# A change to a kernel

A Trainium2 kernel in raw Bass. Each change is traced through the code before it is run; then its result is given, and at the end why.

## The inputs

From the reference program:

~~~python
kernel_name = 'mk_gnn_ffn_d1_gnn_r32_45f451'
~~~

The reference program's inputs, by name, type and shape:

~~~text
x: float32 [3125, 256]
src: int32 [50000]
dst: int32 [50000]
edge_weight: float32 [50000]
L0_gnn_W1: float32 [256, 256]
L0_gnn_b1: float32 [256]
L0_gnn_W2: float32 [256, 256]
L0_gnn_b2: float32 [256]
L0_gnn_eps: float32 [1]
L0_gnn_offset: float32 [256]
L0_gnn_scale: float32 [256]
L0_ffn_Wr: float32 [256, 8]
L0_ffn_br: float32 [8]
L0_ffn_ln_g: float32 [8, 256]
L0_ffn_ln_b: float32 [8, 256]
L0_ffn_W1: float32 [8, 256, 1024]
L0_ffn_b1: float32 [8, 1024]
L0_ffn_W2: float32 [8, 1024, 256]
L0_ffn_b2: float32 [8, 256]
~~~

## The kernel

This version passes the check below. Parts that the changes do not touch are left out, as marked.

~~~python
from contextlib import ExitStack
import numpy as np
import concourse.bass as bass
from concourse import mybir
ALU = mybir.AluOpType
ACT = mybir.ActivationFunctionType
AX_X = mybir.AxisListType.X
F32 = mybir.dt.float32
F16 = mybir.dt.float16
BF16 = mybir.dt.bfloat16
I32 = mybir.dt.int32
U32 = mybir.dt.uint32
U8 = mybir.dt.uint8
P = 128
def moe_gnn_program(nc, x, src, dst, edge_weight, gW1, gb1, gW2, gb2, geps, goffset, gscale,
                    Wr, br, ln_g, ln_b, W1, b1, W2, b2, sum_d):
    N, D = x.shape
    E = src.shape[0]
    NE, _, H = W1.shape
    KC, HC = D // P, H // P
    NT = (N + P - 1) // P
    LAST = N - (NT - 1) * P
    NB = NT
    EC = (E + P - 1) // P
    EFULL = E // P
    EREST = E - EFULL * P
    CH = (80, 104, 104, EC - 288)
    NCH = len(CH)
    HB = 8
    T0 = [sum(CH[:c]) for c in range(NCH)]
    SN = [-(-(C + NB - 1) // HB) * HB for C in CH]
    SB = [sum(SN[:c]) for c in range(NCH)]
    STEPS = sum(SN)
    CMAX = max(CH) + max(CH) % 2
    assert max(SN) <= P and all(t % HB == 0 for t in T0)
    RG = 20
    RING = 32
    LEAD = 2 * HB
    SWB = 3
    LAG = 5
    SR = 2 * HB
    PACK = 4
    KOFF = (NT // 2 + 1) * P
    BIG = float(1 << 20)
    SHIFT = 14
    LOW = 11
    XSCALE = 1024.0
    KTOP = 2
    LN_EPS, GNN_EPS = 1e-5, 1e-10
    RC = KTOP * NT
    FT = (N * KTOP + NE * (P - 1)) // P
    XR = 4
    FT += -FT % XR
    WSCALE = 32.0
    WE = 2 * KC * H
    assert WE == 2 * HC * D
    LATE = (4, 5, 6, 0, 1, 2, 7, 3)
    G = 5
    assert NT % G == 0
    xl_d = nc.dram_tensor("xl_d", (N, 2 * D), F16, kind="Internal").ap()
    xn_d = nc.dram_tensor("xn_d", (N + P, D), F32, kind="Internal").ap()
    biasrow_d = nc.dram_tensor("biasrow_d", (3, D), BF16, kind="Internal").ap()
    with ExitStack() as ctx:
        def sb(name, shape, dt):
            return ctx.enter_context(nc.sbuf_tensor(name, shape, dt))
        def sem(name):
            return ctx.enter_context(nc.semaphore(name))
        bank = [ctx.enter_context(nc.psum_tensor(f"bank{i}", [P, 512], F32)) for i in range(8)]
        Wall = sb("Wall", [P, 2 * NE * WE], F16)
        RA = sb("RA", [P, (NT + 1) * D], F32)
        RB = sb("RB", [P, NT * D], F32)
# ... lines 72 to 74 left out
        def f32view(t, at, n):
            return t[:, 2 * at:2 * (at + n)].bitcast(F32)
        Wbytes = Wall[:, :].bitcast(U8)
        def weights(at, const, n):
            return Wbytes[:, bass.ds(at + 2 * const, 2 * n)].bitcast(F16)
        def w2_part(e, a, part):
            pieces = Wall[:, W2BASE + e * WE + a * 2 * H:W2BASE + e * WE + (a + 1) * 2 * H]
            return pieces.rearrange("p (c two d) -> p c two d", two=2, d=D)[:, :, part, :]
# ... lines 83 to 94 left out
        gb2_rows = f32view(Wall, at, D // 2).bitcast(BF16)[0:3, :]
# ... lines 96 to 118 left out
        PAY = 4
# ... lines 120 to 143 left out
        tile_hot = [f32view(Wall, at + k * P, P) for k in range(2, 4)]
# ... lines 145 to 147 left out
        after = f32view(Wall, at, P).bitcast(F16)[0:NB, :]
        at += P
        row_t = f32view(Wall, at, P)[0:1, :]
# ... lines 151 to 173 left out
        SWF = SWB * HB * P
        TABF = STEPS + STEPS // PACK
        REPF = P
        XEARLY = (NT * D - SWF - TABF - REPF) // D
# ... lines 178 to 194 left out
        def w2_staged(g, a):
            return late_stages[late_stage(g)][:, a * H:(a + 1) * H].rearrange("p (c d) -> p c d", d=D)
# ... lines 197 to 199 left out
        ones = sb("ones", [P, P], F32)
# ... lines 201 to 212 left out
        small = sb("small", [P, 4 * P], F32)
        exp_tab = sb("exp_tab", [1, FT // XR], I32)
        exp_row = sb("exp_row", [1, FT + XR + FT // XR], F32)
        biasT = sb("biasT", [P, P], F32)
        b1T = sb("b1T", [P, NE * HC], F32)
        gb2raw = sb("gb2raw", [P, KC], F32)
        gb2parts = sb("gb2parts", [P, 3, KC], BF16)
        b2_tab = stage[:, 0:NE * D]
        spare = sb("spare", [P, 1], F32)
        slot_tok = sb("slot_tok", [P, FT], I32)
        slot_gate = sb("slot_gate", [P, FT], F32)
        eps1 = sb("eps1", [P, 1], F32)
        Wr_sb = sb("Wr_sb", [P, KC, NE], F32)
        br_bc = sb("br_bc", [P, NE], F32)
        lnt = sb("lnt", [P, 4, NT], F32)
        rstd = sb("rstd", [P, NT], F32)
        nmr = sb("nmr", [P, NT], F32)
        mean1 = sb("mean1", [P, NT], F32)
        warm = sb("warm", [P, 1], F32)
        ends = sb("ends", [P, 1], F32)
        stats = small[:, 0:NT * 6].rearrange("p (t s) -> p t s", s=6)
        at = NT * 6
        cnt, cprev, first = (small[:, at + 32 * k:at + 32 * (k + 1)] for k in range(3))
        at += 96
        room_i, room_f = small[:, at:at + 33].bitcast(I32), small[:, at + 34:at + 67]
        at += 68
        past = small[0:32, at:at + P].bitcast(F16)
        assert at + P <= 4 * P
        rows_in = stage[:, 0:P]
        e_key, e_idx = (stage[:, (k + 1) * 400:(k + 1) * 400 + EC].bitcast(I32) for k in range(2))
        ew = stage[:, 1200:1200 + EC]
        rt = gbuf[:, :, :].rearrange("p a d -> p (a d)")
        def rslice(k, n):
            return rt[:, 200 * k:200 * k + n]
        lg = rslice(0, NT * NE).rearrange("p (t e) -> p t e", e=NE)
        eq = rslice(1, NT * NE).rearrange("p (t e) -> p t e", e=NE)
        cand = rslice(2, NT * NE).rearrange("p (t e) -> p t e", e=NE)
        topv = rslice(3, 2 * NT).rearrange("p (k t) -> p k t", k=2)
        topi = rslice(4, 2 * NT).rearrange("p (k t) -> p k t", k=2)
        r_ok = rslice(5, NT)
        r_e = rslice(6, NT)
        gate = rt[:, 900:900 + 2 * NT].rearrange("p (k t) -> p k t", k=2)
        r_oh = rt[:, 1400:1400 + NE * RC // 2].bitcast(F16)
        r_cum = rt[:, 1600:1600 + NE * RC // 2].bitcast(F16)
        r_pos = rt[:, 0:NE * RC]
        r_posf = rslice(2, RC)
        pos_hi, pos_lo, node_no = (rt[:, 450 + 50 * k:450 + 50 * k + RC] for k in range(3))
        pos_n = rslice(3, RC).bitcast(I32)
        slot_lo = RB[:, :].rearrange("p (c n) -> p c n", n=P)
        slot_hi = RA[:, 0:RC * 2 * FT].rearrange("p (c k n) -> p c k n", k=2, n=FT)
        SCH = RC // 5
# ... lines 264 to 312 left out
        xl_stored = sem("xl_stored")
        spare_zeroed = sem("spare_zeroed")
        counts_ready = sem("counts_ready")
        counts_mm = sem("counts_mm")
        ends_mm = sem("ends_mm")
        room_ready = sem("room_ready")
        past_ready = sem("past_ready")
        table_mm = sem("table_mm")
        bias_mm = sem("bias_mm")
        payload_set = sem("payload_set")
        steps_built = sem("steps_built")
        lanes_built = sem("lanes_built")
        words_built = sem("words_built")
        sort_mm = sem("sort_mm")
        recs_taken = sem("recs_taken")
        gathered = [sem(f"gathered{j}") for j in range(RING)]
        sw_built = sem("sw_built")
        agg_mm = sem("agg_mm")
        agg_added = sem("agg_added")
        staged = [sem(f"staged{k}") for k in range(2)]
        staged_late = [staged[0], sem("staged_late")]
        w_hi = sem("w_hi")
        w_done = sem("w_done")
        b1_mm = sem("b1_mm")
        mlp_in = sem("mlp_in")
        t_mm = sem("t_mm")
        t_out = sem("t_out")
        h1_mm = sem("h1_mm")
        h1_out = sem("h1_out")
        h2_mm = sem("h2_mm")
        h2_relu = sem("h2_relu")
# ... lines 344 to 360 left out
        gb2_in = sem("gb2_in")
        gb2_ready = sem("gb2_ready")
# ... lines 363 to 377 left out
        FULL = (NT - 1) * P
        STORES = 16 * 2 * (NT // G + 1)
        def agg_out(n):
            return bank[1 + n // 2 % 3][:, n % 2 * D:(n % 2 + 1) * D]
        def by_act(t):
            return t >= NT - 2 * G and t % 2 == 1
        def normalised(engine, t):
            n = sum(by_act(k) for k in range(t + 1))
            engine.wait_ge(norm_out, t + 1 - n)
            if n:
                engine.wait_ge(norm_act, n)
        DEEP = NT // 2 // 4 * 4
        def turned_in(t):
            if t < DEEP + 2:
                return t % 2, t - 2
            return t % 4, t - 4
        def groups(c):
            return (CH[c] + RG - 1) // RG
        def group_cols(c, k):
            return range(k * RG, min((k + 1) * RG, CH[c]))
        def sort_tick(c, k):
            return 1 + k * (CH[c] - 22) // CH[c + 1]
        def records_tick(c):
            return sort_tick(c, CH[c + 1] - 1) + 3
        def rank_ticks(c):
            n, whole = groups(c), CH[c - 2] if c > 1 else CH[0] - HB + 5
            gap = 3 if whole > 60 else 2
            m = gap * n
            names = ("total", "start", "base", "ends", "codes", "row", "spread", "place", "table", "take")
            ticks = (2, 4, 6, 9, 12, 15, 16, 18, 20, 23) if whole > 60 else (2, 3, 4, 5, 6, 7, 8, 9, 10, 11)
            at = dict(gap=gap, **{name: m + tick for name, tick in zip(names, ticks)})
            every = (whole - 6 - at["take"]) // n
            at.update(every=every, words=at["take"] + every * (n - 1) + 2)
            assert at["words"] <= whole - 3 and at["take"] - at["place"] <= 2 * every
            return at
        def part_of(i, first, every, n):
            k, off = divmod(i - first, every)
            return k if off == 0 and 0 <= k < n else None
        CONV = [(e, a) for e in range(NE) for a in range(2)]
        CONV_LOAD = {e: e + e // (NE - 1) for e in range(NE)}
        CONV_AT = {6 + 6 * j: j for j in range(len(CONV))}
        assert max(CONV_AT) < CH[-1]
        def late_stage(g):
            return g % 2 if g < NE - 2 else 0
        def late_staged(g):
            n = sum(late_stage(j) == late_stage(g) for j in range(g + 1))
            return n if late_stage(g) else n + sum(load % 2 == 0 for load in CONV_LOAD.values())
        late_tick = lambda j: 8 + 16 * j // 13
        LATE_AT = {late_tick(j): j for j in range(2 * (len(LATE) - 1))}
        def late_load_tick(g):
            last = [j for j in range(g) if late_stage(j) == late_stage(g)]
            return late_tick(2 * last[-1] + 1) + 1 if last else 0
        @block.sync
        def _(sp):
            sp.wait_ge(const_done, 1)
            for a, t in ((src, e_key), (dst, e_idx), (edge_weight, ew)):
                sp.dma_start(t[:, 0:EFULL], a[0:EFULL * P].rearrange("(p c) -> p c", c=EFULL)).then_inc(edges_in, 16)
            for a, t in ((src, e_key), (dst, e_idx), (edge_weight, ew)):
                sp.dma_start(t[0:EREST, EFULL:EC], a[EFULL * P:E].rearrange("(p c) -> p c", c=1)).then_inc(edges_in, 16)
            sp.wait_ge(const_done, 2)
            for g in range(NT // G):
                full = G - 1 if g == NT // G - 1 else G
                at = g * G * P
                sp.dma_start(x_in[:, G * g:G * g + full, :], x[at:at + full * P, :].rearrange("(t p) d -> p t d", p=P)
# ... lines 442 to 450 left out
            sp.dma_start(br_bc[:, :], br.partition_broadcast(P)).then_inc(small_in, 16)
            sp.dma_start(gb2raw[:, :], gb2.rearrange("(p c) -> p c", p=P)).then_inc(gb2_in, 16)
            for g in range(NT // G):
                sp.wait_ge(xl_done, G * (g + 1))
                full = G - 1 if g == NT // G - 1 else G
                at = g * G * P
                sp.dma_start(xl_d[at:at + full * P, :].rearrange("(t p) d -> p t d", p=P), x_parts[:, G * g:G * g + full, :]
                             ).then_inc(xl_stored, 16)
            sp.dma_start(xl_d[FULL:N, :], x_parts[0:LAST, NT - 1, :]).then_inc(xl_stored, 16)
            zrow = zero_h[:, :].bitcast(F32)
            for rows in (xn_d, sum_d):
                for h in range(KC):
                    sp.dma_start(rows[N:N + P, h * P:(h + 1) * P], zrow).then_inc(spare_zeroed, 16)
            sp.wait_ge(xl_stored, 16 * (NT // G + 1))
            sp.wait_ge(acc_set, NT // G)
            sp.dma_start(gw1, gW1.rearrange("(c p) n -> p c n", p=P)).then_inc(mlp_in, 16)
            sp.dma_start(gw2, gW2.rearrange("(c p) n -> p c n", p=P)).then_inc(mlp_in, 16)
            sp.dma_start(gsc_bc, gscale.partition_broadcast(P)).then_inc(mlp_in, 16)
            sp.dma_start(gof_bc, goffset.partition_broadcast(P)).then_inc(mlp_in, 16)
            sp.dma_start(x1[:, 0:XEARLY, :], x[0:XEARLY * P, :].rearrange("(t p) d -> p t d", p=P)).then_inc(x_early, 16)
            sp.wait_ge(gb2_ready, 1)
            sp.dma_start(biasrow_d.rearrange("k (p c) -> p k c", p=P), gb2parts[:, :, :]).then_inc(gb2_in, 16)
            sp.wait_ge(gb2_in, 32)
            sp.dma_start(gb2_rows, biasrow_d).then_inc(mlp_in, 16)
            sp.wait_ge(payload_set, 1)
            sp.wait_ge(bias_mm, 2)
            def load_w1(e, n):
                sp.dma_start(stages[n % 2].rearrange("p (c h) -> p c h", c=KC),
                             W1[e, :, :].rearrange("(c p) h -> p c h", p=P)).then_inc(staged[n % 2], 16)
            def load_w2(g):
                before = [j for j in range(g) if late_stage(j) == late_stage(g)]
                if late_stage(g) and not before:
                    sp.wait_ge(agg_added, STEPS)
                else:
                    sp.wait_ge(w_done, len(CONV) + (2 * (before[-1] + 1) if before else 0))
                sp.dma_start(late_stages[late_stage(g)].rearrange("p (c d) -> p c d", c=HC),
                             W2[LATE[g], :, :].rearrange("(c p) d -> p c d", p=P)).then_inc(staged_late[late_stage(g)], 16)
            for e, n in CONV_LOAD.items():
                if n == 1:
                    sp.wait_ge(recs_taken, NCH)
                if e >= 2:
                    sp.wait_ge(w_done, 2 * (e - 1) if e < NE - 1 else 2 * e)
                load_w1(e, n)
            load_w2(0)
            sp.wait_ge(x1_cleared, 1)
            sp.dma_start(x1[:, XEARLY:NT - 1, :], x[XEARLY * P:FULL, :].rearrange("(t p) d -> p t d", p=P)).then_inc(x_late, 16)
            sp.dma_start(x1[0:LAST, NT - 1, :], x[FULL:N, :]).then_inc(x_late, 16)
            def store_rows(g, rows, dst_d, ready):
                if ready is norm_out:
                    normalised(sp, G * (g + 1) - 1)
                else:
                    sp.wait_ge(ready, G * (g + 1))
                last = g == NT // G - 1
                full = G - 1 if last else G
                at = g * G * P
                sp.dma_start(dst_d[at:at + full * P, :].rearrange("(t p) d -> p t d", p=P),
                             rows[:, G * g:G * g + full, :]).then_inc(rows_stored, 16)
                if last:
                    sp.dma_start(dst_d[FULL:N, :], rows[0:LAST, NT - 1, :]).then_inc(rows_stored, 16)
            for n in range(NT + 3 * G):
                for g in range(1, len(LATE)):
                    if n == late_load_tick(g):
                        load_w2(g)
                if n >= 2 * G - 1 and (n + 1) % G == 0 and (n + 1) // G - 2 < NT // G:
                    store_rows((n + 1) // G - 2, x1, sum_d, x1_done)
                if n >= 2 * G + 2 and (n - 2) % G == 0 and (n - 2) // G - 2 < NT // G:
                    store_rows((n - 2) // G - 2, xn, xn_d, norm_out)
            sp.wait_ge(w_done, len(CONV) + 2 * len(LATE))
# ... lines 519 to 522 left out
        def _(pool):
            steps = [0]
            def link(ins):
                steps[0] += 1
                ins.then_inc(pool_step, 1)
                pool.wait_ge(pool_step, steps[0])
# ... lines 529 to 570 left out
            link(pool.tensor_copy(rep, iota_i[:, 0:2 * P].rearrange("p (n c) -> p n c", c=2)))
            pool.memset(lane_h[:, EC:], 0.0)
            link(pool.memset(step_h[:, EC:], 0.0))
            pool.nop().then_inc(const_done, 1)
            link(pool.tensor_copy(own_rep, own_h.rearrange("p (b a) -> p b a", a=1).to_broadcast([N2, NB, RG])))
            link(pool.tensor_copy(blk_rep, iota_h[:, 0:NB].rearrange("p (b a) -> p b a", a=1).to_broadcast([P, NB, RG])))
            pool.nop().then_inc(const_done, 1)
            for n in range(NT + 1):
                if n < NT:
                    pool.wait_ge(hi_rows, n + 1)
                    pool.tensor_scalar(x_in[:, n, :], x_in[:, n, :], rstd[:, n:n + 1], nmr[:, n:n + 1], ALU.mult, ALU.add
                                       ).then_inc(xl_rows, 1)
                if n:
                    pool.wait_ge(xl_rows, n)
                    pool.tensor_tensor(x_parts[:, n - 1, D:2 * D], x_in[:, n - 1, :], x_parts[:, n - 1, 0:D], ALU.subtract
                                       ).then_inc(xl_done, 1)
            pool.memset(RA[:, :], 0.0).then_inc(acc_zeroed, 1)
            pool.wait_ge(xl_stored, 16 * (NT // G + 1))
            for c in range(NCH):
                pool.wait_ge(recs_taken, c + 1)
                for t in range(T0[c], T0[c] + CH[c]):
                    if t >= RING:
                        of = max(k for k in range(NCH) if T0[k] <= t - RING)
                        k = t - RING - T0[of]
                        pool.wait_ge(agg_mm, SB[of] + (SN[of] if k == CH[of] - 1 else k + NB))
                    pool.indirect_dma_start(
                        out=ring[:, t % RING * 2 * D:(t % RING + 1) * 2 * D], out_offset=None, in_=xl_d,
                        in_offset=bass.IndirectOffsetOnAxis(ap=rec_i[:, t:t + 1].bitcast(U32), axis=0),
                    ).then_inc(gathered[t % RING], 16)
            def shift(g):
                rows = x1[:, G * g:G * (g + 1), :]
                pool.tensor_tensor(rows, rows, gof_bc.rearrange("p (a d) -> p a d", a=1).to_broadcast([P, G, D]),
                                   ALU.add).then_inc(x_shift, 1)
            pool.wait_ge(mlp_in, 80)
            pool.wait_ge(x_early, 16)
            pool.wait_ge(agg_added, STEPS)
            for t in range(NT):
                pool.tensor_tensor(acc[:, t, :], acc[:, t, :], acc_odd[:, t * D:(t + 1) * D], ALU.add).then_inc(acc_sum, 1)
                if t >= 2 * G - 1 and (t + 1) % G == 0:
                    g = (t + 1) // G - 2
                    if g == XEARLY // G:
# ... lines 612 to 627 left out
            def node_rows(t):
                return bass.IndirectOffsetOnAxis(ap=slot_tok[:, t:t + 1].bitcast(U32), axis=0)
            def gather(t):
                pool.indirect_dma_start(out=xs[t % XR], out_offset=None, in_=xn_d, in_offset=node_rows(t)
                                        ).then_inc(xs_in[t % XR], 16)
# ... lines 633 to 647 left out
        def _(pe):
# ... lines 649 to 656 left out
            def column_counts(c, k):
                pe.wait_ge(oh_built, sum(groups(j) for j in range(c)) + k + 1)
                for t in group_cols(c, k):
                    m = mm(ranks[0:NB, t:t + 1], e_oh[c % 2][:, :, t], one_h[:, 0:1], start=True, stop=True)
                m.then_inc(col_counts, 1)
            def starts_of_blocks(c):
                pe.wait_ge(totals_ready, c + 1)
                mm(ranks[0:NB, 160:161], above[0:NB, 0:NB], incl[:, CH[c] - 1:CH[c]], start=True, stop=True).then_inc(block_starts, 1)
            def ends_of_pairs(c):
                pe.wait_ge(pairs_ready, c + 1)
                mm(ranks[0:NB, 164:165], upto[0:NB, 0:NB], pairs_n, start=True, stop=True).then_inc(pair_ends, 1)
            def row_of_codes(c):
                pe.wait_ge(codes_ready, c + 1)
                mm(ranks[0:1, 192:192 + SN[c]], down_h, sel[:, 0:SN[c]], start=True, stop=True)
                mm(ranks[0:1, 320:320 + SN[c]], delta_h, sel[:, 0:SN[c]], start=True, stop=True)
                mm(ranks[0:SN[c], 450:451], sel[:, 0:SN[c]], delta_h, start=True, stop=True).then_inc(code_row, 1)
            def places(c, k):
                n = sum(groups(j) for j in range(c)) + k
                cols = group_cols(c, k)
                w = len(cols) * NB
                pe.wait_ge(spread_built, n + 1)
                if n >= 2:
                    pe.wait_ge(place_taken, n - 1)
                o = bank[4 + n % 2][:, 0:w].rearrange("p (b t) -> p b t", b=NB)
                mm(o, above_big[:, :], e_oh[c % 2][:, :, cols[0]:cols[-1] + 1], start=True, stop=False)
                mm(o, unit_h, spread_d[n % 3][:, :, 0:len(cols)], start=False, stop=True).then_inc(place_mm, 1)
            def rank_part(c, i):
                at = rank_ticks(c)
# ... lines 685 to 695 left out
                    places(c, k)
            def sort_step(c, k):
                n, s = T0[c] + k, (T0[c] + k) % SR
                if n % HB == 0:
                    pe.wait_ge(lanes_built, n // HB + 1)
                pe.wait_ge(words_built, n + 1)
                if c and k == 0:
                    pe.wait_ge(idx_out, c)
                mm(bank[0][:, 0:PAY * SN[c]], lo_hot[:, n // HB % 2, n % HB // 2, :, n % 2],
                   hi_word[:, s, 0:2 * SN[c]].bitcast(F16), start=k == 0, stop=k == CH[c] - 1).then_inc(sort_mm, 1)
            def turn_indices(c):
                pe.wait_ge(idx_out, c + 1)
                nc.tensor.transpose(misc[0:SN[c], 0:P], idx_s[:, 0:SN[c]], ident[:, :]).then_inc(idx_turned, 1)
            def indices_by_tile(c):
                pe.wait_ge(idx_back, c + 1)
                mm(misc[:, P:P + CH[c]], idx_t[0:SN[c], :], tile_hot[c % 2][0:SN[c], 0:CH[c]], start=True, stop=True).then_inc(idx_mm, 1)
            words = {}
            def ring_slot(c, i):
                h, k = divmod(SB[c] + i, PACK)
                if k == 0:
                    if i == 0:
                        pe.wait_ge(steps_ready, c + 1)
                    words[h] = nc.s_assert_within(pe.value_load(slot_tab[0:1, h:h + 1]), min_val=0, max_val=RING ** PACK - 1,
                                                  skip_runtime_bounds_check_because="a word holds PACK slots of the ring")
                return (words[h] // RING ** k) % RING * (2 * D)
            def agg_step(c, i):
                n = SB[c] + i
                at = pe.snap(ring_slot(c, i))
                pe.wait_ge(sw_built, n + 1)
                if n % 2 == 0 and n >= 6:
                    pe.wait_ge(agg_added, n - 4)
                if i < CH[c]:
                    t = T0[c] + i
                    pe.wait_ge(gathered[t % RING], 16 * (t // RING + 1))
                o = agg_out(n)
                high, low = (Sw[:, n // HB % SWB, k, n % HB // 2, :, n % 2] for k in range(2))
                mm(o, high, ring[:, bass.ds(at, D)], start=True, stop=False)
                mm(o, low, ring[:, bass.ds(at, D)], start=False, stop=False)
                mm(o, high, ring[:, bass.ds(at + D, D)], start=False, stop=True).then_inc(agg_mm, 1)
            def ln_b_product(j):
                e, a = CONV[j]
                load = CONV_LOAD[e]
                pe.wait_ge(staged[load % 2], 16 * (load // 2 + 1))
                if j:
                    pe.wait_ge(w_done, j)
                for hc in range(HC // 2):
                    for kc in range(KC):
                        w = kc * H + (HC // 2 * a + hc) * P
                        m = mm(misc[:, hc:hc + 1], stages[load % 2][:, w:w + P],
                               biasT[:, 80 + KC * e + kc:81 + KC * e + kc], start=kc == 0, stop=kc == KC - 1)
                m.then_inc(b1_mm, 1)
# ... lines 747 to 749 left out
            pe.wait_ge(w_peak, 1)
            mm(misc[0:1, 0:P], w_max[:, 0:1], ident[:, :], start=True, stop=True).then_inc(w_rows, 1)
            ends_of_pairs(0)
            pe.wait_ge(w_tops, 1)
            mm(misc[:, 200:201], ones[0:1, :], w_top, start=True, stop=True).then_inc(scale_mm, 1)
            row_of_codes(0)
            pe.wait_ge(const_done, 4)
# ... lines 757 to 759 left out
            pe.wait_ge(scale_ready, 1)
            nc.tensor.transpose(misc[:, 0:P], rows_in, ident[:, :]).then_inc(bias_mm, 1)
            for i in range(CH[0]):
                sort_step(0, i)
# ... lines 764 to 768 left out
            for c in range(NCH):
                k = 0
                for i in range(SN[c]):
# ... lines 772 to 782 left out
                    if c + 1 == NCH and i + 1 in CONV_AT:
                        ln_b_product(CONV_AT[i + 1])
            pe.wait_ge(agg_added, STEPS)
            pe.wait_ge(mlp_in, 80)
            for n in range(-2, NT + 2 * G + 4):
                t = n + 2
# ... lines 789 to 835 left out
            mm(misc[:, 32:32 + NE], ones[:, :], cnt[:, 0:NE], start=True, stop=True)
            mm(misc[0:NE, 64:65], cnt[:, 0:NE], ones[:, 0:1], start=True, stop=True).then_inc(counts_mm, 1)
            pe.wait_ge(room_ready, 1)
            mm(misc[0:NE, 96:97], upto[0:NE, 0:NE], room_f[0:NE, 32:33], start=True, stop=True).then_inc(ends_mm, 1)
            pe.wait_ge(past_ready, 1)
            mm(misc[0:1, 128:128 + FT], one_h32[0:NE, :], past[0:NE, 0:FT], start=True, stop=True).then_inc(table_mm, 1)
            for c in range(RC):
                if c % 2 == 0:
# ... lines 844 to 850 left out
            def turn(t, q, n):
                pe.wait_ge(xs_in[q], 16 * n)
                pe.wait_ge(fx_split, t + 1)
                for kc in range(KC):
                    m = nc.tensor.transpose(bank[6 + q % 2][:, kc * P:kc * P + P], xs[q][:, kc * P:kc * P + P], ident[:, :])
                m.then_inc(ft_mm, 1)
            def experts(group):
                word = pe.value_load(exp_tab[0:1, bass.ds(group, 1)], min_val=0, max_val=NE ** (XR + 2) - 1)
                return [(word // NE ** k) % NE for k in range(XR + 2)]
# ... lines 860 to 886 left out
            def up(t, q, ex):
                e = pe.snap(ex * (2 * WE))
                for hc in range(HC):
                    up_part(t, q, e, hc)
            def down(t, q, ex):
                e = pe.snap(ex * (2 * WE))
                for hc in range(HC):
                    down_part(t, q, e, hc)
            def up_and_down(tu, qu, exu, td, qd, exd):
                eu = pe.snap(exu * (2 * WE))
                ed = pe.snap(exd * (2 * WE))
                for hc in range(HC):
                    up_part(tu, qu, eu, hc)
                    down_part(td, qd, ed, hc)
# ... lines 901 to 923 left out
        def _(act):
            act.nop().then_inc(gelu_done, 4)
            def root(nth, lo, hi):
                act.wait_ge(var_ready, nth)
                act.activation(rstd[:, lo:hi], lnt[:, 2, lo:hi], ACT.Sqrt).then_inc(root_done, 1)
            passed = lambda t: x_parts[:, t, 0:D].bitcast(BF16)
            for t in range(NT):
                if t % G == 0:
                    act.wait_ge(x_group[t // G], 32 if t // G == NT // G - 1 else 16)
                last = act.activation(passed(t), x_in[:, t, :], ACT.Copy, accum_out=lnt[:, 3, t:t + 1])
            last.then_inc(sums_done, 1)
# ... lines 935 to 950 left out
            def words(n):
                act.wait_ge(steps_built, n // HB + 1)
                S = SN[max(c for c in range(NCH) if T0[c] <= n)]
                for k in range(2):
                    last = act.activation(hi_word[:, n % SR, k * S:(k + 1) * S], hi_hot[:, n // HB % 2, n % HB // 2, 0:S, n % 2],
                                          ACT.Copy, scale=pay[k][:, n:n + 1])
                last.then_inc(words_built, 1)
            def sw_low(n):
                act.wait_ge(sw_hi, n // HB + 1)
                high, low = (Sw[:, n // HB % SWB, k, n % HB // 2, :, n % 2] for k in range(2))
                act.activation(low, high, ACT.Copy,
                               scale=rec_r[:, n:n + 1]).then_inc(sw_built, 1)
# ... lines 963 to 977 left out
            def w1_high(e, a, load):
                act.wait_ge(staged[load % 2], 16 * (load // 2 + 1))
                if e == NE - 1:
                    assert load % 2 == 0
                    act.wait_ge(w_done, 2 * e)
                act.activation(Wall[:, e * WE + a * H:e * WE + (a + 1) * H], stages[load % 2][:, a * H:(a + 1) * H], ACT.Copy,
                               scale=biasT[:, 64 + KC * e + a:65 + KC * e + a]).then_inc(w_hi, 1)
            def w2_high(g, a):
                act.wait_ge(staged_late[late_stage(g)], 16 * late_staged(g))
                act.activation(w2_part(LATE[g], a, 0), w2_staged(g, a), ACT.Copy, scale=WSCALE).then_inc(w_hi, 1)
            act.wait_ge(g_scaled, 1)
            act.wait_ge(recs_taken, NCH)
            for i in range(SN[-1]):
                if SB[-1] + i + LEAD < STEPS:
# ... lines 992 to 995 left out
            def late(j):
                e = LATE[j // 2]
                if e == 0 and j % 2 == 0:
                    act.wait_ge(acc_sum, NT)
                if e == NE - 1 and j % 2 == 0:
                    act.wait_ge(w_done, len(CONV) + j)
                w2_high(j // 2, j % 2)
            act.wait_ge(agg_added, STEPS)
            for n in range(-2, NT + 2 * G + 4):
                t = n + 2
# ... lines 1006 to 1058 left out
            def x_high(t, q):
                act.wait_ge(ft_mm, 2 + t + 1)
                act.wait_ge(up_mm, 2 * t + 2)
                act.activation(xhi[q], bank[6 + q][:, 0:D], ACT.Copy).then_inc(fx_hi, 1)
            def expert_word(group):
                return act.value_load(exp_tab[0:1, bass.ds(group, 1)], min_val=0, max_val=NE ** (XR + 2) - 1)
            def gelu(t, q, word, k):
                e = act.snap((word // NE ** k) % NE * HC)
                act.wait_ge(h_split, t + 1)
                for hb in range(2):
                    act.wait_ge(up_mm, 4 + 2 * t + hb + 1)
                    for hc in range(HC // 2 * hb, HC // 2 * (hb + 1)):
                        m = act.activation(h32[q][:, hc * P:hc * P + P], bank[2 * q + hb][:, (hc % 4) * P:(hc % 4) * P + P],
                                           ACT.Gelu, bias=b1T[:, bass.ds(e + hc, 1)], scale=1.0 / WSCALE)
                    m.then_inc(gelu_done, 1)
            def y_scale(t, q):
                act.wait_ge(y_out, 2 + t + 1)
                act.activation(ysb[q], ysb[q], ACT.Copy, scale=slot_gate[:, bass.ds(t, 1)]).then_inc(y_scaled, 1)
# ... lines 1077 to 1097 left out
        def _(dve):
            steps = [0]
            def link(ins):
                steps[0] += 1
                ins.then_inc(dve_step, 1)
                dve.wait_ge(dve_step, steps[0])
# ... lines 1104 to 1112 left out
            def column_hots(c, k):
                cols = group_cols(c, k)
                n, c0 = len(cols), T0[c] + k * RG
                number = blk_rep[:, :, 0:n] if c else iota_h[:, 0:NB].rearrange("p (b a) -> p b a", a=1).to_broadcast([P, NB, n])
                dve.tensor_tensor(e_oh[c % 2][:, :, cols[0]:cols[-1] + 1], number,
                                  blk_h[:, c0:c0 + n].rearrange("p (a t) -> p a t", a=1).to_broadcast([P, NB, n]),
                                  ALU.is_equal).then_inc(oh_built, 1)
            def totals(c):
                C = CH[c]
                dve.wait_ge(col_counts, sum(groups(j) for j in range(c + 1)))
                link(dve.tensor_tensor_scan(incl[:, 0:C], ones[0:NB, 0:C], ranks[0:NB, 0:C], 0.0, ALU.mult, ALU.add))
                dve.nop().then_inc(totals_ready, 1)
            def bases(c):
                C = CH[c]
# ... lines 1127 to 1140 left out
            def codes(c):
                C, S = CH[c], SN[c]
# ... lines 1143 to 1157 left out
            def step_table(c):
                C, S = CH[c], SN[c]
# ... lines 1160 to 1176 left out
            def spread(c, k):
                cols = group_cols(c, k)
                n, w = sum(groups(j) for j in range(c)) + k, len(cols)
                if n >= 3:
                    dve.wait_ge(place_mm, n - 2)
                own = own_rep[:, :, 0:w] if c else own_h.rearrange("p (b a) -> p b a", a=1).to_broadcast([N2, NB, w])
                dve.tensor_tensor(spread_d[n % 3][:, :, 0:w], own,
                                  base_h[:, cols[0]:cols[-1] + 1].rearrange("p (a t) -> p a t", a=1).to_broadcast([N2, NB, w]),
                                  ALU.mult).then_inc(spread_built, 1)
            def take_places(c, k):
                cols = group_cols(c, k)
                n, w = sum(groups(j) for j in range(c)) + k, len(cols)
                dve.wait_ge(place_mm, n + 1)
                dve.tensor_reduce(pos_f[:, cols[0]:cols[-1] + 1], bank[4 + n % 2][:, 0:w * NB].rearrange("p (b t) -> p t b", b=NB),
                                  AX_X, ALU.max).then_inc(place_taken, 1)
            def lanes(c):
                C, c0 = CH[c], T0[c]
                dve.wait_ge(place_taken, sum(groups(j) for j in range(c + 1)))
                link(dve.tensor_scalar(pos_i[:, 0:C], pos_f[:, 0:C], -BIG, None, ALU.add))
                link(dve.tensor_scalar(pos_j[:, 0:C], pos_i[:, 0:C], P - 1, None, ALU.bitwise_and))
                link(dve.tensor_scalar(lane_h[:, c0:c0 + C], pos_j[:, 0:C], float(P), None, ALU.add))
                link(dve.tensor_scalar(pos_j[:, 0:C], pos_i[:, 0:C], 7, P - 1, ALU.arith_shift_right, ALU.bitwise_and))
                link(dve.tensor_scalar(pos_i[:, 0:C], pos_i[:, 0:C], SHIFT, None, ALU.arith_shift_right))
                link(dve.scalar_tensor_tensor(out=step_h[:, c0:c0 + C], in0=pos_j[:, 0:C], scalar=float(P), in1=pos_i[:, 0:C],
                                              op0=ALU.add, op1=ALU.add))
# ... lines 1202 to 1222 left out
            def moments(lo, hi):
                m0, v0, m1, v1 = (stats[:, lo:hi, k] for k in (1, 2, 4, 5))
                mean, dev, var = (lnt[:, k, lo:hi] for k in range(3))
                link(dve.tensor_tensor(mean, m0, m1, ALU.add))
                link(dve.tensor_tensor(dev, m0, m1, ALU.subtract))
                link(dve.tensor_tensor(var, v0, v1, ALU.add))
                link(dve.scalar_tensor_tensor(out=dev, in0=dev, scalar=0.25, in1=dev, op0=ALU.mult, op1=ALU.mult))
                link(dve.scalar_tensor_tensor(out=var, in0=var, scalar=1.0 / D, in1=dev, op0=ALU.mult, op1=ALU.add))
            def refine(r_, v_, tmp):
                link(dve.reciprocal(r_, r_))
                link(dve.tensor_tensor(tmp, r_, r_, ALU.mult))
                link(dve.scalar_tensor_tensor(out=tmp, in0=tmp, scalar=-0.5, in1=v_, op0=ALU.mult, op1=ALU.mult))
                link(dve.scalar_tensor_tensor(out=r_, in0=tmp, scalar=1.5, in1=r_, op0=ALU.add, op1=ALU.mult))
            def coefficients(nth, lo, hi):
                dve.wait_ge(root_done, nth)
                refine(rstd[:, lo:hi], lnt[:, 2, lo:hi], lnt[:, 1, lo:hi])
                link(dve.scalar_tensor_tensor(out=nmr[:, lo:hi], in0=lnt[:, 0, lo:hi], scalar=-0.5, in1=rstd[:, lo:hi],
                                              op0=ALU.mult, op1=ALU.mult))
            for k in range(groups(0)):
                column_hots(0, k)
            def node_and_index(at):
                link(dve.tensor_scalar(blk_i[:, at], e_key[:, at], P - 1, None, ALU.bitwise_and))
                dve.tensor_scalar(pay_h[0][:, at, 1], blk_i[:, at], float(P), None, ALU.add)
                link(dve.tensor_scalar(off_zero[:, at], e_idx[:, at], float(KOFF), float(P), ALU.is_ge, ALU.mult))
                dve.scalar_tensor_tensor(out=pay_h[1][:, at, 1], in0=e_idx[:, at], scalar=-float(KOFF), in1=off_zero[:, at],
                                         op0=ALU.add, op1=ALU.add)
            def weight_halves(at):
                link(dve.tensor_scalar(w_s[:, at], ew[:, at], w_scale[:, 0:1], None, ALU.mult))
                link(dve.tensor_copy(pay_h[0][:, at, 0], w_s[:, at]))
                link(dve.tensor_tensor(pay_h[1][:, at, 0], w_s[:, at], pay_h[0][:, at, 0], ALU.subtract))
# ... lines 1253 to 1278 left out
            def variances():
                dve.wait_ge(squares_done, 1)
                link(dve.tensor_scalar(lnt[:, 2, :], lnt[:, 1, :], 1.0 / D, LN_EPS, ALU.mult, ALU.add))
                dve.nop().then_inc(var_ready, 1)
            def scale_and_shift():
                dve.wait_ge(root_done, 1)
                refine(rstd[:, :], lnt[:, 2, :], lnt[:, 1, :])
                link(dve.tensor_scalar(rstd[:, :], rstd[:, :], XSCALE, None, ALU.mult))
                link(dve.tensor_tensor(nmr[:, :], lnt[:, 0, :], rstd[:, :], ALU.mult))
                dve.nop().then_inc(ln_ready, 1)
# ... lines 1289 to 1297 left out
            def sort_batch(j, w):
                n, s = j * HB, j % 2
                c = max(k for k in range(NCH) if T0[k] <= n)
                h = (w + 1) // 2
                number = lambda rows: rep[:, 0:rows, :].rearrange("p (a n) c -> p a n c", a=1).to_broadcast([P, h, rows, 2])
                along = lambda a, rows: (a[:, n:n + 2 * h].rearrange("p (h a c) -> p h a c", a=1, c=2)
                                         .to_broadcast([P, h, rows, 2]))
                if j >= 2:
                    dve.wait_ge(sort_mm, n - HB)
                dve.tensor_tensor(hi_hot[:, s, 0:h, 0:SN[c], :], number(SN[c]), along(step_h, SN[c]), ALU.is_equal
                                  ).then_inc(steps_built, 1)
                dve.tensor_tensor(lo_hot[:, s, 0:h, :, :], number(P), along(lane_h, P), ALU.is_equal).then_inc(lanes_built, 1)
            def records(c):
                S, at = SN[c], slice(SB[c], SB[c] + SN[c])
                dve.wait_ge(sort_mm, T0[c] + CH[c])
                sorted_halves = bank[0][:, 0:PAY * S].rearrange("p (k n two) -> p k n two", k=2, two=2)
                node, high, index, low = (sorted_halves[:, k, :, 1 - h] for k in range(2) for h in range(2))
# ... lines 1315 to 1322 left out
                                              op0=ALU.is_equal, op1=ALU.add))
                link(dve.reciprocal(rec_r[:, at], rec_r[:, at]))
                link(dve.tensor_tensor(rec_r[:, at], rec_r[:, at], step_f[:, 0:S], ALU.mult))
            def indices_back(c):
                dve.wait_ge(idx_turned, c + 1)
                dve.wait_ge(steps_ready, c + 1)
                link(dve.tensor_copy(idx_t[0:SN[c], :], bank[7][0:SN[c], 0:P]))
                dve.nop().then_inc(idx_back, 1)
            def indices(c):
                C, c0 = CH[c], T0[c]
                dve.wait_ge(idx_mm, c + 1)
                link(dve.tensor_scalar(step_f[:, 0:C], bank[7][:, P:P + C], 0.0, -float(P), ALU.is_gt, ALU.mult))
                link(dve.scalar_tensor_tensor(out=rec_i[:, c0:c0 + C], in0=bank[7][:, P:P + C], scalar=float(KOFF), in1=step_f[:, 0:C],
                                              op0=ALU.add, op1=ALU.add))
                dve.nop().then_inc(recs_taken, 1)
            dve.wait_ge(const_done, 5)
            sort_batch(0, HB)
            for n in range(CH[0]):
                if n % HB == 0 and n + HB < CH[0]:
                    sort_batch(n // HB + 1, HB)
                if n == 0:
                    step_table(0)
                if n == HB:
                    node_and_index(rest)
                    weight_halves(rest)
                    dve.nop().then_inc(payload_set, 1)
                    dve.wait_ge(const_done, 6)
                if n >= HB:
                    rank_part(1, n - HB)
            records(0)
            indices_back(0)
# ... lines 1354 to 1359 left out
            def sw_batch(j):
                n, s = j * HB, j % SWB
                number = rep.rearrange("p (a n) c -> p a n c", a=1).to_broadcast([P, HB // 2, P, 2])
                along = lambda a: (a[:, n:n + HB].rearrange("p (h a c) -> p h a c", a=1, c=2)
                                   .to_broadcast([P, HB // 2, P, 2]))
                if j >= SWB:
                    dve.wait_ge(agg_mm, (j - SWB + 1) * HB)
                high = Sw[:, s, 0, :, :, :]
                link(dve.tensor_tensor(high, number, along(rec_key), ALU.is_equal))
                dve.tensor_tensor(high, high, along(rec_w), ALU.mult).then_inc(sw_hi, 1)
            def rows_of(n):
                return nc.s_assert_within(dve.value_load(blk_tab[0:1, n:n + 1]), min_val=0, max_val=NB * D,
                                          skip_runtime_bounds_check_because="a step's block is one of NB or the one after them")
            def agg_add(n, at):
                if n % 2 == 0:
                    dve.wait_ge(agg_mm, n + 2)
                if n >= 2:
                    dve.wait_ge(agg_added, n - 1)
                a = (acc_odd if n % 2 else RA)[:, bass.ds(at, D)]
                dve.tensor_tensor(a, a, agg_out(n), ALU.add).then_inc(agg_added, 1)
            def w1_low(j):
                e, a = CONV[j]
                dve.wait_ge(w_hi, j + 1)
                dve.scalar_tensor_tensor(out=Wall[:, e * WE + (KC + a) * H:e * WE + (KC + a + 1) * H],
                                         in0=stages[CONV_LOAD[e] % 2][:, a * H:(a + 1) * H], scalar=biasT[:, 64 + KC * e + a:65 + KC * e + a],
                                         in1=Wall[:, e * WE + a * H:e * WE + (a + 1) * H],
                                         op0=ALU.mult, op1=ALU.subtract)
                dve.wait_ge(b1_mm, 2 * e + a + 1)
                at = e * HC + a * (HC // 2)
                dve.tensor_tensor(b1T[:, at:at + HC // 2], biasT[:, at:at + HC // 2],
                                  bank[7][:, 0:HC // 2], ALU.add).then_inc(w_done, 1)
            def w2_low(g, a):
                e = LATE[g]
                dve.wait_ge(w_hi, len(CONV) + 2 * g + a + 1)
                dve.scalar_tensor_tensor(out=w2_part(e, a, 1), in0=w2_staged(g, a), scalar=WSCALE, in1=w2_part(e, a, 0),
                                         op0=ALU.mult, op1=ALU.subtract).then_inc(w_done, 1)
            def late(j):
                w2_low(j // 2, j % 2)
# ... lines 1398 to 1403 left out
            for c in range(NCH):
# ... lines 1405 to 1424 left out
                if c == 0:
                    dve.wait_ge(gb2_in, 16)
                    for part in range(3):
                        link(dve.tensor_copy(gb2parts[:, part, :], gb2raw[:, :]))
                        if part < 2:
                            link(dve.tensor_tensor(gb2raw[:, :], gb2raw[:, :], gb2parts[:, part, :], ALU.subtract))
                    dve.nop().then_inc(gb2_ready, 1)
                    dve.wait_ge(bias_mm, 2)
                    link(dve.tensor_scalar(biasT[:, 64:80], biasT[:, 64:80], WSCALE, None, ALU.mult))
                    dve.nop().then_inc(g_scaled, 1)
            dve.wait_ge(agg_mm, STEPS)
            link(dve.memset(x1[:, NT - 1, :], 0.0))
            dve.nop().then_inc(x1_cleared, 1)
            dve.wait_ge(mlp_in, 80)
            nstat = 0
            def row_stats(rows, t):
                dve.bn_stats(stats[:, t, :], rows[:, t, :]).then_inc(stats_done, 1)
# ... lines 1442 to 1484 left out
            link(dve.tensor_tensor(lnt[:, 1, :], lnt[:, 1, :], lnt[:, 3, :], ALU.mult))
            def place(nth, B, T, oh, cum, work, S, pos, table, misc=bank[7]):
                flat = oh.rearrange("p b t -> p (b t)")
                cflat = cum.rearrange("p b t -> p (b t)")
# ... lines 1489 to 1577 left out
            def x_low(t, q):
                dve.wait_ge(fx_hi, t + 1)
                dve.wait_ge(up_mm, 2 * t + 2)
                dve.tensor_tensor(xlo[q], bank[6 + q][:, 0:D], xhi[q], ALU.subtract).then_inc(fx_split, 1)
            def h_parts(t, q):
                dve.wait_ge(gelu_done, 4 + 2 * t + 2)
                dve.wait_ge(down_mm, t + 1)
                dve.tensor_copy(hhi[q], h32[q]).then_inc(hhi_done, 1)
                dve.wait_ge(hhi_done, t + 1)
                dve.tensor_tensor(hlo[q], h32[q], hhi[q], ALU.subtract).then_inc(h_split, 1)
            def expert_word(group):
                return dve.value_load(exp_tab[0:1, bass.ds(group, 1)], min_val=0, max_val=NE ** (XR + 2) - 1)
            def y_rows(t, q, word, k):
                b = dve.snap((word // NE ** k) % NE * D)
                dve.wait_ge(down_mm, 2 + t + 1)
                dve.wait_ge(y_free, t + 1)
                dve.scalar_tensor_tensor(out=ysb[q], in0=b2_tab[:, bass.ds(b, D)], scalar=WSCALE, in1=bank[4 + q][:, D:2 * D],
                                         op0=ALU.mult, op1=ALU.add).then_inc(y_half, 1)
                dve.wait_ge(y_half, t + 1)
                dve.tensor_tensor(ysb[q], ysb[q], bank[4 + q][:, 0:D], ALU.add).then_inc(y_out, 1)
# ... lines 1598 to 1616 left out
_OUT = ((3125, 256), "float32")
_SPARE = 128
def kernel(**inputs):
# ... lines 1620 to 1624 left out
    for name, a in inputs.items():
        a = np.ascontiguousarray(a)
        arrays[f"in_{name}"] = a
        args.append(nc.dram_tensor(f"in_{name}", a.shape, mybir.dt.from_np(a.dtype), kind="ExternalInput").ap())
    out = nc.dram_tensor("out_dram", (_OUT[0][0] + _SPARE, _OUT[0][1]), F32, kind="ExternalOutput").ap()
# ... lines 1630 to 1633 left out
~~~

## The check

Each version is built for the chip and then run in the instruction-level simulator with its race detector on. The run must end, and the outputs must be finite and agree with the reference within bounds. A version can fail by a data race, a semaphore race, a deadlock, NaN or inf, wrong values, a read of memory that it has not written, or a refusal by the build. The simulator fills memory that was never written with NaN and refuses most reads of bytes that still belong to an earlier tile.

## Change 1, to the kernel above

~~~diff
--- before.py
+++ after.py
@@ -238,6 +238,7 @@
         at += 68
         past = small[0:32, at:at + P].bitcast(F16)
         assert at + P <= 4 * P
+        last_tab = small[0:1, 0:EC].bitcast(I32)
         rows_in = stage[:, 0:P]
         e_key, e_idx = (stage[:, (k + 1) * 400:(k + 1) * 400 + EC].bitcast(I32) for k in range(2))
         ew = stage[:, 1200:1200 + EC]
@@ -325,6 +326,8 @@
         words_built = sem("words_built")
         sort_mm = sem("sort_mm")
         recs_taken = sem("recs_taken")
+        last_steps = sem("last_steps")
+        tile_free = sem("tile_free")
         gathered = [sem(f"gathered{j}") for j in range(RING)]
         sw_built = sem("sw_built")
         agg_mm = sem("agg_mm")
@@ -417,6 +420,8 @@
         CONV_LOAD = {e: e + e // (NE - 1) for e in range(NE)}
         CONV_AT = {6 + 6 * j: j for j in range(len(CONV))}
         assert max(CONV_AT) < CH[-1]
+        def w1_tile(e):
+            return (T0[1] + 12, T0[-1] - 8)[e] if e < 2 else T0[-1] + 10 * e - 9
         def late_stage(g):
             return g % 2 if g < NE - 2 else 0
         def late_staged(g):
@@ -468,10 +473,6 @@
             sp.dma_start(gsc_bc, gscale.partition_broadcast(P)).then_inc(mlp_in, 16)
             sp.dma_start(gof_bc, goffset.partition_broadcast(P)).then_inc(mlp_in, 16)
             sp.dma_start(x1[:, 0:XEARLY, :], x[0:XEARLY * P, :].rearrange("(t p) d -> p t d", p=P)).then_inc(x_early, 16)
-            sp.wait_ge(gb2_ready, 1)
-            sp.dma_start(biasrow_d.rearrange("k (p c) -> p k c", p=P), gb2parts[:, :, :]).then_inc(gb2_in, 16)
-            sp.wait_ge(gb2_in, 32)
-            sp.dma_start(gb2_rows, biasrow_d).then_inc(mlp_in, 16)
             sp.wait_ge(payload_set, 1)
             sp.wait_ge(bias_mm, 2)
             def load_w1(e, n):
@@ -485,12 +486,36 @@
                     sp.wait_ge(w_done, len(CONV) + (2 * (before[-1] + 1) if before else 0))
                 sp.dma_start(late_stages[late_stage(g)].rearrange("p (c d) -> p c d", c=HC),
                              W2[LATE[g], :, :].rearrange("(c p) d -> p c d", p=P)).then_inc(staged_late[late_stage(g)], 16)
-            for e, n in CONV_LOAD.items():
+            def next_w1(e, n):
                 if n == 1:
                     sp.wait_ge(recs_taken, NCH)
                 if e >= 2:
                     sp.wait_ge(w_done, 2 * (e - 1) if e < NE - 1 else 2 * e)
                 load_w1(e, n)
+            def release(c, k):
+                if k == 0:
+                    sp.wait_ge(last_steps, c + 1)
+                if k == CH[c] - 1:
+                    sp.wait_ge(agg_mm, SB[c] + SN[c])
+                else:
+                    t = T0[c] + k
+                    sp.wait_ge(agg_mm, sp.value_load(last_tab[0:1, t:t + 1], min_val=1, max_val=STEPS))
+                sp.sem_inc(tile_free, 1)
+            def second_bias():
+                sp.wait_ge(gb2_ready, 1)
+                sp.dma_start(biasrow_d.rearrange("k (p c) -> p k c", p=P), gb2parts[:, :, :]).then_inc(gb2_in, 16)
+                sp.wait_ge(gb2_in, 32)
+                sp.dma_start(gb2_rows, biasrow_d).then_inc(mlp_in, 16)
+            loads = list(CONV_LOAD.items())
+            for c in range(NCH):
+                for k in range(CH[c] if c + 1 < NCH else CH[c] - RING):
+                    if loads and T0[c] + k >= w1_tile(loads[0][0]):
+                        next_w1(*loads.pop(0))
+                    if T0[c] + k == T0[1] + 8:
+                        second_bias()
+                    release(c, k)
+            for e, n in loads:
+                next_w1(e, n)
             load_w2(0)
             sp.wait_ge(x1_cleared, 1)
             sp.dma_start(x1[:, XEARLY:NT - 1, :], x[XEARLY * P:FULL, :].rearrange("(t p) d -> p t d", p=P)).then_inc(x_late, 16)
@@ -590,9 +615,7 @@
                 pool.wait_ge(recs_taken, c + 1)
                 for t in range(T0[c], T0[c] + CH[c]):
                     if t >= RING:
-                        of = max(k for k in range(NCH) if T0[k] <= t - RING)
-                        k = t - RING - T0[of]
-                        pool.wait_ge(agg_mm, SB[of] + (SN[of] if k == CH[of] - 1 else k + NB))
+                        pool.wait_ge(tile_free, t - RING + 1)
                     pool.indirect_dma_start(
                         out=ring[:, t % RING * 2 * D:(t % RING + 1) * 2 * D], out_offset=None, in_=xl_d,
                         in_offset=bass.IndirectOffsetOnAxis(ap=rec_i[:, t:t + 1].bitcast(U32), axis=0),
@@ -708,6 +731,7 @@
                 nc.tensor.transpose(misc[0:SN[c], 0:P], idx_s[:, 0:SN[c]], ident[:, :]).then_inc(idx_turned, 1)
             def indices_by_tile(c):
                 pe.wait_ge(idx_back, c + 1)
+                mm(misc[0:1, 256:256 + CH[c]], ones[0:SN[c], 0:1], tile_hot[c % 2][0:SN[c], 0:CH[c]], start=True, stop=True)
                 mm(misc[:, P:P + CH[c]], idx_t[0:SN[c], :], tile_hot[c % 2][0:SN[c], 0:CH[c]], start=True, stop=True).then_inc(idx_mm, 1)
             words = {}
             def ring_slot(c, i):
@@ -1335,6 +1359,9 @@
                 link(dve.scalar_tensor_tensor(out=rec_i[:, c0:c0 + C], in0=bank[7][:, P:P + C], scalar=float(KOFF), in1=step_f[:, 0:C],
                                               op0=ALU.add, op1=ALU.add))
                 dve.nop().then_inc(recs_taken, 1)
+                link(dve.tensor_tensor_scan(row_t[:, 0:C], ones[0:1, 0:C], bank[7][0:1, 256:256 + C], float(SB[c]), ALU.mult, ALU.add))
+                link(dve.tensor_copy(last_tab[:, c0:c0 + C], row_t[:, 0:C]))
+                dve.nop().then_inc(last_steps, 1)
             dve.wait_ge(const_done, 5)
             sort_batch(0, HB)
             for n in range(CH[0]):
~~~

### Trace

1. The diff, in order.
- `last_tab`: partition 0 of `small`, columns 0 to EC, read as I32.
- Two new semaphores, `last_steps` and `tile_free`.
- `w1_tile(e)`: tiles 92 and T0[3]-8 = 280 for e = 0 and 1, then 288+10e-9, which is 299, 309, ..., 349.
- SP: the `gb2_rows` pair of DMAs becomes `second_bias`, at tile T0[1]+8 = 88. The W1 loads become `next_w1`, spread among calls of `release`.
- Pool: the gather wait changes from `agg_mm` with a static bound to `tile_free >= t-RING+1`.
- PE: one more matmul into `misc[0:1, 256:256+CH]`.
- DVE: a scan into `row_t`, a copy to `last_tab`, and a nop raising `last_steps`, all after `recs_taken`.

2. Sizes. The output has 3125 rows, so NT = NB = 25. `e_key` and `e_idx` lie 400 columns apart, so EC is at most 400. SN ≤ 128 bounds the last chunk at 104 tiles. The new PSUM columns end by 360 < 512, and `row_t` has 128 columns. `last_tab` fits in the 512 columns of `small`.

3. What does the scan compute? `indices_by_tile` sums `idx_t` over a tile's steps through `tile_hot`, so `tile_hot[s, t]` is 1 where step s belongs to tile t. Ones in place of `idx_t` give the number of steps of tile t. The scan with ones, mult and add, starting at SB[c], gives the `agg_mm` count after tile t's last step. Both operands are fp32 and the counts stay under 1000, so they are exact. Padding steps can only matter past the real ones, and for k = CH-1 `release` uses SB+SN instead. `step_table`, which fills the slots, is partly left out; the selection of indices already needs each real step under its tile.

4. Is the new matmul's PSUM use sound? Both matmuls have start=True and stop=True on disjoint columns of bank 7. The Trainium skill's PSUM page says `first_mm` clears written bits over the bank but not data, so the first result stays readable. Matmuls complete in program order, so `idx_mm` on the second covers the first. `ones[0:SN,0:1]` and `tile_hot` share K = SN.

5. Can PE write bank 7 again while the scan reads it? `recs_taken` is raised before the scan now, so it no longer covers the last read. The next writers are `turn_indices(c+1)` and, in chunk 3, `ln_b_product(0)` at i = 5. `turn_indices` waits `idx_out`, raised with `records(c+1)` (partly left out), which on DVE's queue follows `indices(c)`. For `ln_b_product(0)`, the even step i = 4 waits `agg_added >= SB[3]`, so every add of chunk 2 is done. The tick formulas put `indices(3)` near tick CH[2]-15 of chunk 2's DVE loop, ahead of those last adds, and `link` makes the scan complete. That wait closes it.

6. `row_t` lies in Wall, which ACT overwrites with weights after `recs_taken >= NCH`. Can ACT's weight writes, the first of them `w1_high(0,0)`, start while the last scan or copy uses `row_t`? ACT first needs `sw_low(SB[3]+16)`, which waits `sw_hi` of a batch whose `sw_batch` itself waits `agg_mm >= (j-2)*8`, that is SB[3]. On DVE that batch comes after chunk 2's products are finished, thus after the scan. The first conversion comes around tick 6. Ordered. Other uses of `row_t` are in hidden DVE code; rank ticks for `table` (about 38) are far from the ticks of `indices`.

7. `last_tab` against `stats`, `cnt` and `room_i`, which share `small`. The printed ones are written after DVE's `agg_mm >= STEPS`. Every value load precedes a `tile_free` increment on SP; gather EC-1 needs `tile_free >= EC-RING`; exactly T0[3]+CH[3]-RING = EC-RING releases exist. The chain SP, pool, gather, PE, `agg_mm`, DVE orders read before write. Chunks use disjoint columns, and `last_steps` covers the write before the first read.

8. Ring reuse. Gather 32 waits `tile_free >= 1`: SP has waited for `agg_mm` at tile 0's last step. The middle gather 112 waits 81: tile 80 has been released. Since last steps rise with t, the count names the right tile. `agg_mm` comes with matmul completion, so no read of the slot remains.

9. Can releasing deadlock with PE? Step i waits for tile i, which needs tile i-32 released, whose count is at most i-32+25 = i-7. That is within steps already issued. At a chunk border the last tile waits SB+SN, as in the old bound.

10. SP blocked at `second_bias`: `gb2_ready` follows chunk 0 on DVE. Releases through 87 let gathers reach 119, so chunk 0 completes. At 280, `recs_taken >= 4` comes within chunk 2; gathers reach 311, beyond chunk 2's last tile 287. Load 0 at tile 92 waits on nothing more, and is later than before, so its stage has no new early writer.

11. SP blocked at `next_w1(e)`, e = 2 to 6: w_done 2(e-1) is made at tick 12e-12. Gathers reach k = 10e+22. For e = 6 that is 60 against 82. For e = 7, w_done 14 comes at tick 84, and gathers reach 92. These waits can be met.

12. The reverse: PE at `ln_b_product(2e)` has done 12e+6 steps of chunk 3 and waits for load e, while SP must first pass release k = 10e-10. The worst count is 10e-10+25 = 10e+15. For e = 2 that is 35 against 30, a possible cycle. It needs nearly all 24 block borders inside the first 11 tiles. The edges are sorted by node block within a chunk, so spread-out nodes place about 3 borders there: near 14 against 30. For e = 3 about 26 against 42; for e = 7 about 76 against 90. Only a heavily skewed draw would stop it; `setup_inputs` is not printed.

13. Moved and removed waits. `gb2_ready`, `gb2_in >= 32`, `payload_set` and `bias_mm` all remain. `mlp_in` still reaches 80, and its readers wait for 80. After the loop `load_w2(0)` waits w_done 16, with all W1 loads issued. W1 stage counts are unchanged: `staged[0]` gets loads 0, 2, 4, 6 and 8.

14. Operands: `tensor_tensor_scan` with a PSUM input appears already in `totals`, and only one input is PSUM. The copy converts fp32 to I32 in SBUF. SP's register load and a wait on a register value are new for this engine; nothing printed forbids them. The value range 1 to STEPS holds.

15. Weighing. The riskiest access is the scan's read of bank 7 after `recs_taken`; `pe.wait_ge(agg_added, n - 4)` closes it. The cycle of step 12 needs skewed data. What remains is unseen aliasing of `small` and support for the register wait. The forecast is that it passes.

Verdict before the run: it passes the check (chance of passing: 77 in 100).

### Result

The version passed the check. It also gave the right result on a Trainium2 chip.

## Why change 1 passed

A near version deadlocked:

~~~text
DeadlockException: Deadlock detected!
simulate(): machine quiescent with 17 timeline(s) still parked — deadlock:
  core 0 I-21806: parked on SemWait { wait: SyncWait { sync_type: semaphore, id: 163, ant_name: Some("steps_built"), wait_mode: sem_ge_imm, wait_value: Some(19), wait_reg: None }, receive_overhead_ns: 8 }
  core 0 I-25290: parked on SemWait { wait: SyncWait { sync_type: semaphore, id: 203, ant_name: Some("agg_mm"), wait_mode: sem_ge_imm, wait_value: Some(34), wait_reg: None }, receive_overhead_ns: 11 }
[cut]
~~~

From that version to this one:

~~~diff
--- before.py
+++ after.py
@@ -422,5 +422,5 @@
         assert max(CONV_AT) < CH[-1]
         def w1_tile(e):
-            return (0, T0[-1] - 8)[e] if e < 2 else T0[-1] + 10 * e - 9
+            return (T0[1] + 12, T0[-1] - 8)[e] if e < 2 else T0[-1] + 10 * e - 9
         def late_stage(g):
             return g % 2 if g < NE - 2 else 0
@@ -474,8 +474,4 @@
             sp.dma_start(gof_bc, goffset.partition_broadcast(P)).then_inc(mlp_in, 16)
             sp.dma_start(x1[:, 0:XEARLY, :], x[0:XEARLY * P, :].rearrange("(t p) d -> p t d", p=P)).then_inc(x_early, 16)
-            sp.wait_ge(gb2_ready, 1)
-            sp.dma_start(biasrow_d.rearrange("k (p c) -> p k c", p=P), gb2parts[:, :, :]).then_inc(gb2_in, 16)
-            sp.wait_ge(gb2_in, 32)
-            sp.dma_start(gb2_rows, biasrow_d).then_inc(mlp_in, 16)
             sp.wait_ge(payload_set, 1)
             sp.wait_ge(bias_mm, 2)
@@ -506,4 +502,9 @@
                     sp.wait_ge(agg_mm, sp.value_load(last_tab[0:1, t:t + 1], min_val=1, max_val=STEPS))
                 sp.sem_inc(tile_free, 1)
+            def second_bias():
+                sp.wait_ge(gb2_ready, 1)
+                sp.dma_start(biasrow_d.rearrange("k (p c) -> p k c", p=P), gb2parts[:, :, :]).then_inc(gb2_in, 16)
+                sp.wait_ge(gb2_in, 32)
+                sp.dma_start(gb2_rows, biasrow_d).then_inc(mlp_in, 16)
             loads = list(CONV_LOAD.items())
             for c in range(NCH):
@@ -511,4 +512,6 @@
                     if loads and T0[c] + k >= w1_tile(loads[0][0]):
                         next_w1(*loads.pop(0))
+                    if T0[c] + k == T0[1] + 8:
+                        second_bias()
                     release(c, k)
             for e, n in loads:
~~~

The change makes SP the only source of `tile_free`, which every gather from tile 32 on needs. Any long wait on SP placed before a `release` can therefore stop the ring. `gb2_ready` is such a wait: DVE raises it in its `if c == 0:` part, after chunk 0's work. The lines that keep it right are `if T0[c] + k == T0[1] + 8:` and `second_bias()`: at tile 88, SP has released tiles 0 to 87. Gathers can then reach tile 119, past chunk 0's last tile 79, so DVE can reach `gb2_ready`.

The near version had `sp.wait_ge(gb2_ready, 1)` ahead of all releases. The pool stops at tile 32, which needs `tile_free >= 1`. PE finishes steps 0 to 31 and holds at step 32 for the gather. `agg_add(32)` asks for `agg_mm >= 34`, exactly the parked value of I-25290 (likely DVE). I-21806, waiting for `steps_built` 19, is likely ACT's `words` for tiles 144 to 151, fed by the stalled DVE.

Before the change the pool waited for `agg_mm` itself, so SP's early wait held up no gather. The deciding rule, in-order waits forming a cycle, comes from the code and the message.

The trace in hindsight. The forecast was right. Step 10 decided it: 88 releases before `second_bias` let gathers reach 119, and chunk 0 ends at tile 79. Step 9's bound i-7, and step 12's 35 against 30 and 76 against 90, recount correctly. 

The result settles step 14's doubt about SP's register load and its wait on a register, and step 12's skewed draw for the tested inputs only; a heavily skewed draw was not run. Steps 5 and 6 rested partly on left-out DVE and ACT loops for where `indices(3)` and the `sw_low` calls fall. Step 7 covered only the printed users of `small`.

To carry over. When an engine takes over the release of ring slots, list every other wait on that engine's queue and check that the slots already released let the awaited producer get there. Count it at each wait, as with `gb2_ready` before the first release against after 88.
